# A change to a kernel

A Trainium2 kernel in raw Bass. Each change is traced through the code before it is run; then its result is given, and at the end why.

## The inputs

From the reference program:

~~~python
kernel_name = 'mk_seq_postln_d1_jaxref_r8_88e634'
~~~

The reference program's inputs, by name, type and shape:

~~~text
L0_attn_hidden_states: float32 [4, 512, 256]
L0_attn_Wq: float32 [256, 256]
L0_attn_Wk: float32 [256, 256]
L0_attn_Wv: float32 [256, 256]
L0_attn_Wb: float32 [256, 8]
L0_attn_conv_q: float32 [256, 4]
L0_attn_conv_k: float32 [256, 4]
L0_attn_conv_v: float32 [256, 4]
L0_attn_norm_w: float32 [32]
L0_attn_Wo: float32 [256, 256]
L0_ffn_Wr: float32 [256, 8]
L0_ffn_Wg: float32 [8, 256, 176]
L0_ffn_Wu: float32 [8, 256, 176]
L0_ffn_Wd: float32 [8, 176, 256]
~~~

## The kernel

This version passes the check below. Parts that the changes do not touch are left out, as marked.

~~~python
from contextlib import ExitStack
import concourse.bass as bass
from concourse import mybir
F32 = mybir.dt.float32
F32R = mybir.dt.float32r
I32 = mybir.dt.int32
ALU = mybir.AluOpType
ACT = mybir.ActivationFunctionType
AX = mybir.AxisListType
P = 128
B, T, D = 4, 512, 256
H, DH, TAPS = 8, 32, 4
HG, HL = 2, 4
C = 32
NC = T // C
G = HG * NC
KT = D // P
TT = T // P
E, I, TOP = 8, 176, 2
F = E * I
FT = F // P
BANK = 512
L2_EPS, RMS_EPS, LN_EPS = 1e-6, 1e-5, 1e-5
# ... lines 24 to 30 stand in the diff
    return ap.rearrange("p (g i) -> p g i", i=C)
def along(ap, n):
# ... lines 33 to 39 stand in the diff
        return ctx.enter_context(nc.semaphore(name))
    with ctx:
# ... lines 42 to 46 left out
        wd_hi, wd_lo = (sb(f"wd_{s}", [P, FT, D], F32R) for s in ("hi", "lo"))
# ... lines 48 to 51 left out
        ident = sb("ident", [P, P])
        eye = sb("eye", [P, C])
        causal = sb("causal", [P, C])
        before = sb("before", [P, E, E])
        xT_hi, xT_lo = (sb(f"xT_{s}", [P, KT, T], F32R) for s in ("hi", "lo"))
        y = sb("y", [P, 3, HG * T])
        tok = sb("tok", [P, 3, G * C])
# ... lines 59 to 76 stand in the diff
        h = sb("h", [P, F])
        hT_hi, hT_lo = (sb(f"hT_{s}", [P, 2, 4, P], F32R) for s in ("hi", "lo"))
        stats2, mv2 = sb("stats2", [P, TT, 6]), sb("mv2", [P, TT, 2])
# ... lines 80 to 96 stand in the diff
        of_hi, of_lo = (w[:].rearrange("p k t -> p (k t)") for w in (xT_hi, xT_lo))
        yout = x2
# ... lines 99 to 105 left out
        PIECES = list(pieces())
        slots = [h[:, k * KT * 2 * I:(k + 1) * KT * 2 * I] for k in range(2)]
        def slot(j):
            hi = PIECES[j][0]
            n = hi.shape[1] * hi.shape[2]
# ... lines 111 to 117 stand in the diff
        py = ctx.enter_context(nc.psum_tensor("py", [P, BANK], F32))
        paf = pa[:].rearrange("p r n -> p (r n)")
        pa64 = paf.rearrange("p (g n) -> p g n", n=2 * C)
        names = """ld_x ld_res ld_small ld_w ld_slot0 ld_slot1 st_out
# ... lines 122 to 125 left out
            mm3_done qe_done pu_done mt_done bdM_done qet_done bdQe_done s_done rec_done o_ready
# ... lines 127 to 144 stand in the diff
                sp.dma_start(out[bass.ds(b, 1), :, :].rearrange("o (t p) n -> p (o t) n", p=P), yout[:]).then_inc(s["st_out"], 16)
            load_x(0)
# ... lines 147 to 157 left out
            for j, (hi, lo, src, n) in enumerate(PIECES):
                if j >= 2:
                    sp.wait_ge(s["stage_free"], j - 1)
                if j < E:
                    for half, w in enumerate(src):
# ... lines 163 to 177 stand in the diff
        def _(pe):
            def three(dst, a_hi, a_lo, b_hi, b_lo, first, last):
                pe.matmul(dst, a_hi, b_hi, start=first, stop=False)
                pe.matmul(dst, a_hi, b_lo, start=False, stop=False)
                return pe.matmul(dst, a_lo, b_hi, start=False, stop=last)
# ... lines 183 to 189 stand in the diff
                    last.then_inc(s["xT_ready"], 1)
            def projections(b):
                pe.wait_ge(s["xT_lo_done"], KT * (b + 1))
                for n in range(7):
# ... lines 194 to 196 left out
                    for k in range(KT):
                        if n == 0:
                            a, c = wb_hi[:, k, :], wb_lo[:, k, :]
                        else:
                            j, hg = divmod(n - 1, HG)
                            a, c = (w[:, k, j, hg * P:(hg + 1) * P] for w in (w_hi, w_lo))
# ... lines 203 to 215 stand in the diff
                pe.wait_ge(s["bdT_done"], b + 1)
# ... lines 217 to 220 left out
                pe.wait_ge(s["bdKt_done"], b + 1)
                for r in range(4):
                    pe.wait_ge(s["wu_done"], 4 * b + r + 1)
# ... lines 224 to 230 stand in the diff
                    pe.wait_ge(s["n_done"], 4 * b + r + 1)
# ... lines 232 to 238 stand in the diff
                for c in range(1, NC - 1):
                    pe.wait_ge(s["s_done"], (NC - 1) * b + c)
                    for hg in range(HG):
# ... lines 242 to 247 stand in the diff
                for hg in range(HG):
                    for c in range(NC):
                        last = pe.matmul(pa[:, 2 + hg, c * C:(c + 1) * C], bd2[:, hg * NC + c, :, :].rearrange("p h i -> p (h i)"), S[:, hg, c, :], start=True, stop=True)
                    last.then_inc(s["o_ready"], 1)
            def out_projection(b):
                pe.wait_ge(s["otok_done"], HG * (b + 1))
                pe.wait_ge(s["of_lo_done"], b + 1)
                for t in range(TT):
                    for hg in range(HG):
                        at = hg * T + t * P
                        last = three(pa[:, t, 0:D], of_hi[:, at:at + P], of_lo[:, at:at + P], wo_hi[:, hg, :], wo_lo[:, hg, :], hg == 0, hg == HG - 1)
                    last.then_inc(s["wo_ready"], 1)
            def router(b):
# ... lines 261 to 266 left out
                for t in range(TT):
                    for k in range(KT):
# ... lines 269 to 332 stand in the diff
                for q in range(HL):
                    rows = slice(q * C, q * C + C)
# ... lines 335 to 342 stand in the diff
            def taps_and_silu(b):
                act.wait_ge(s["proj_free"], 7 * b + 1)
                act.activation(blocks_of_beta(th), btr.rearrange("p (c r) -> p r c", r=C)[:, 0:HG, :], ACT.Tanh, scale=0.5).then_inc(s["th_done"], 1)
                for j in range(3):
                    for hg in range(HG):
                        n = HG * j + hg
                        act.wait_ge(s["proj_ready"], 7 * b + n + 2)
                        act.activation(y[:, j, hg * T:(hg + 1) * T], pa[:, (n + 3) % 4, :], ACT.Copy,
                                       scale=taps[:, j, hg, TAPS - 1:TAPS]).then_inc(s["tap_done"], 1)
# ... lines 352 to 357 stand in the diff
            def silu(b, j):
# ... lines 359 to 372 stand in the diff
                    act.wait_ge(s["mm2_done"], 4 * b + r + 1)
                    act.activation(WU[:, 8 * r:8 * r + 8, :], pa64[:, 8 * r:8 * r + 8, :], ACT.Copy).then_inc(s["wu_done"], 1)
                for r in range(4):
                    act.wait_ge(s["m_done"], 4 * b + r + 1)
                    act.activation(Nst[:, 8 * r:8 * r + 8, :], pa64[:, 8 * r:8 * r + 8, C:2 * C], ACT.Copy).then_inc(s["n_done"], 1)
                act.wait_ge(s["mm4_done"], 4 * (b + 1))
                act.wait_ge(s["pm_done"], b + 1)
# ... lines 380 to 386 stand in the diff
                act.wait_ge(s["qet_done"], b + 1)
                spread(bd2, QeT, s["bdQe_done"])
# ... lines 389 to 394 stand in the diff
                if b is not FIRST:
                    act.wait_ge(s["gu_ready"], TT * E * b)
                for k in range(KT):
                    act.wait_ge(s["x2T_ready"], KT * b + k + 1)
# ... lines 399 to 417 stand in the diff
            def high_parts(part):
# ... lines 419 to 440 stand in the diff
                k_rs, q_rs = rs[:, 0:G], rs[:, G:2 * G]
                pool.wait_ge(s["rs_done"], b + 1)
                pool.tensor_tensor(blocks(kn), blocks(tok[:, 0, :]), along(k_rs, C), ALU.mult).then_inc(s["norm_done"], 1)
                pool.wait_ge(s["norm_done"], 4 * b + 1)
                pool.tensor_tensor(R[:, :, 0:C], blocks(kn), along(nbeta[:], C), ALU.mult).then_inc(s["norm_done"], 1)
                pool.tensor_tensor(blocks(qn), blocks(tok[:, 1, :]), along(q_rs, C), ALU.mult).then_inc(s["norm_done"], 1)
                pool.wait_ge(s["tok_done"], 3 * (b + 1))
                pool.tensor_tensor(R[:, :, C:2 * C], blocks(tok[:, 2, :]), along(beta[:], C), ALU.mult).then_inc(s["norm_done"], 1)
            def mask_p(b):
                pool.wait_ge(s["pt_done"], b + 1)
# ... lines 451 to 457 stand in the diff
            def settled(ins):
                own[0] += 1
                ins.then_inc(s["pool_a"], 1)
# ... lines 461 to 468 left out
            pool.affine_select(out=before[:], in_=before[:], compare_op=ALU.is_gt, fill=0.0, base=0, pattern=[[1, E], [-1, E]], channel_multiplier=0).then_inc(s["const_ok"], 1)
            def low_parts(part):
# ... lines 471 to 487 stand in the diff
                def __init__(self, semaphore, per_batch):
                    self.sem, self.per, self.n, self.b = semaphore, per_batch, 0, 0
                def begin(self, b, n=0):
                    self.b, self.n = b, n
                def __call__(self, ins):
                    self.n += 1
                    ins.then_inc(self.sem, 1)
# ... lines 495 to 501 stand in the diff
                o(dve.tensor_scalar(i, i, -1.0, MAGIC, ALU.mult, ALU.add))
# ... lines 503 to 512 left out
            def moments(o, st, m, var):
                o(dve.tensor_tensor(m[:, :, 0], st[:, :, 1], st[:, :, 4], ALU.add))
                o(dve.tensor_tensor(m[:, :, 1], st[:, :, 1], st[:, :, 4], ALU.subtract))
                o(dve.tensor_tensor(var, st[:, :, 2], st[:, :, 5], ALU.add))
                o.wait()
                o(dve.tensor_scalar(var, var, 1.0 / D, LN_EPS, ALU.mult, ALU.add))
                o(dve.scalar_tensor_tensor(m[:, :, 1], m[:, :, 1], 0.25, m[:, :, 1], ALU.mult, ALU.mult))
                o(dve.tensor_scalar(m[:, :, 0], m[:, :, 0], 0.5, None, ALU.mult))
                o.wait()
# ... lines 522 to 528 stand in the diff
            def convolve(b):
                dve.wait_ge(s["proj_ready"], 7 * b + 1)
                dve.transpose(btr, pa[:, 2, :]).then_inc(s["proj_free"], 1)
                for j in range(3):
                    last = [0, 0]
                    for shift in range(1, TAPS):
                        for hg in range(HG):
                            n = HG * j + hg
# ... lines 537 to 580 stand in the diff
                own(dve.tensor_copy(X[:, C::2 * C + 2], A[:, C::2 * C + 2]))
                size = 2
                while size < C:
                    pairs = C // (2 * size)
                    rows = min(size, 8)
# ... lines 586 to 591 stand in the diff
                                at = slice(hi + r0, hi + r0 + rows)
                                if half == 0:
                                    left, right = A3[:, at, lo:hi], X3[:, lo:hi, lo:hi]
                                else:
# ... lines 596 to 601 stand in the diff
                                o3 = Y3(k, size)[:, r0:r0 + rows, :] if half == 0 else X3[:, hi + r0:hi + r0 + rows, lo:hi]
# ... lines 603 to 608 stand in the diff
                    dve.wait_ge(s["mm4_done"], 4 * b + r + 1)
                    gs = slice(8 * r, 8 * r + 8)
# ... lines 611 to 617 stand in the diff
                    dve.tensor_tensor(blocks(Qe)[:, gs, :], pa64[:, gs, 0:C], blocks(qn)[:, gs, :], ALU.add).then_inc(s["qe_done"], 1)
# ... lines 619 to 625 left out
                for c in range(1, NC - 1):
# ... lines 627 to 645 stand in the diff
                dve.wait_ge(s["ld_res"], 16 * (b + 1))
                if b is not FIRST:
# ... lines 648 to 656 left out
                for t in range(TT):
                    if t == TT - 1:
# ... lines 659 to 668 stand in the diff
                    dve.wait_ge(s["x2T_hi_done"], KT * b + k + 1)
                    dve.tensor_tensor(x2T_lo[:, k, :], pa[:, k, :], wide(x2T_hi[:, k, :]), ALU.subtract).then_inc(s["x2T_lo_done"], 1)
# ... lines 671 to 680 left out
                own.wait()
# ... lines 682 to 695 stand in the diff
                own(dve.tensor_reduce(row[:, 1, :], rank[:], AX.X, ALU.add))
                own.wait()
# ... lines 698 to 722 stand in the diff
                    for u in range(TT):
                        ins = dve.tensor_scalar(yout[:, u, :], yout[:, u, :], mv2[:, u, 0:1], rs2[:, u:u + 1], ALU.subtract, ALU.mult)
# ... lines 725 to 751 left out
            dve.tensor_tensor(w_lo[:], stage, wide(w_hi[:]), ALU.subtract)
            dve.tensor_tensor(wr_lo[:], wr_raw[:], wide(wr_hi[:]), ALU.subtract)
# ... lines 754 to 784 stand in the diff
# ... lines 785 to 796 left out
~~~

## The check

Each version is built for the chip and then run in the instruction-level simulator with its race detector on. The run must end, and the outputs must be finite and agree with the reference within bounds. A version can fail by a data race, a semaphore race, a deadlock, NaN or inf, wrong values, a read of memory that it has not written, or a refusal by the build. The simulator fills memory that was never written with NaN and refuses most reads of bytes that still belong to an earlier tile.

## Change 1, to the kernel above

~~~diff
--- before.py
+++ after.py
@@ -24,7 +24,8 @@
 MAGIC = float(0x5F3759DF)
 HT_CHUNKS = [(0, 4), (4, 8), (8, FT)]
 NHT = len(HT_CHUNKS)
-DVE_ATTENTION, DVE_EXPERTS = 145, 25
+STEPS = TT * E + 4
+DVE_PREPARE, DVE_MIX, DVE_EXPERTS = 28, 117, 25
 def wide(ap):
     return ap.bitcast(F32)
 def blocks(ap):
@@ -33,7 +34,7 @@
     return ap.unsqueeze(2).broadcast_to((ap.shape[0], ap.shape[1], n))
 def build(nc, x, wq, wk, wv, wb, cq, ck, cv, norm_w, wo, wr, wg, wu, wd, out):
     ctx = ExitStack()
-    FIRST = 0
+    FIRST, LAST = 0, B - 1
     def sb(name, shape, dt=F32):
         return ctx.enter_context(nc.sbuf_tensor(name, shape, dt))
     def sem(name):
@@ -59,18 +60,19 @@
         big = sb("big", [P, 2 * G * C])
         bd1 = sb("bd1", [P, G, HL, C])
         bd2 = sb("bd2", [P, G, HL, C])
+        zb = sb("zb", [P, G * C])
         R = sb("R", [P, G, 2 * C])
         A = sb("A", [P, C * C])
         X = sb("X", [P, C * C])
-        Y = sb("Y", [P, 256])
         beta, nbeta, th = sb("beta", [P, G]), sb("nbeta", [P, G]), sb("th", [P, G])
         ss, rs, rt = sb("ss", [P, 2 * G]), sb("rs", [P, 2 * G]), sb("rt", [P, 2 * G])
         ri = sb("ri", [P, 2 * G], I32)
+        so, ro, to = sb("so", [P, G]), sb("ro", [P, G]), sb("to", [P, G])
+        io = sb("io", [P, G], I32)
         x2 = sb("x2", [P, TT, D])
         stats, mv = sb("stats", [P, TT, 6]), sb("mv", [P, TT, 2])
         x2T_hi, x2T_lo = (sb(f"x2T_{s}", [P, KT, T], F32R) for s in ("hi", "lo"))
         lg, pr = sb("lg", [P, TT, E]), sb("pr", [P, TT, E])
-        pair, tie = sb("pair", [P, TT, E, E]), sb("tie", [P, TT, E, E])
         rank, cw = sb("rank", [P, TT, E]), sb("cw", [P, TT, E])
         row = sb("row", [P, 4, TT])
         sg = sb("sg", [P, 2, I])
@@ -80,17 +82,19 @@
         va2, rs2, rt2 = sb("va2", [P, TT]), sb("rs2", [P, TT]), sb("rt2", [P, TT])
         ri2 = sb("ri2", [P, TT], I32)
         xin = y[:, 0, :].rearrange("p (t n) -> p t n", t=TT)
-        knf, QeT = y[:, 0, :], y[:, 0, :]
-        pt, otok = y[:, 1, :], y[:, 1, :]
-        TTr, on = y[:, 2, :], y[:, 2, :]
-        kn, Mx, of = tok[:, 0, :], tok[:, 0, :], tok[:, 0, :]
-        qn, Qe = tok[:, 1, :], tok[:, 1, :]
-        Mt = tok[:, 2, :]
-        xres = tok[:, 2, :].rearrange("p (t n) -> p t n", t=TT)
-        btr, sq, prod = big[:, 0:T], big[:], big[:]
+        sq = y[:].rearrange("p j n -> p (j n)")
+        btr = y[:, 2, 0:T]
+        xres = y[:, 2, :].rearrange("p (t n) -> p t n", t=TT)
+        kn, TTr, Mx, QeT = (tok[:, 0, :] for _ in range(4))
+        qn, Qe = (tok[:, 1, :] for _ in range(2))
+        knf, pt = (tok[:, 2, :] for _ in range(2))
+        Mt, otok, of = (zb[:] for _ in range(3))
+        Y = zb[:, 0:256]
+        pair, tie = (zb[:, j * TT * E * E:(j + 1) * TT * E * E].rearrange("p (t e f) -> p t e f", t=TT, e=E) for j in range(2))
         rhs1 = big[:].rearrange("p (g n) -> p g n", n=2 * C)
+        prod = big[:]
         Nst, PU = (big[:, j * G * C:(j + 1) * G * C].rearrange("p (g n) -> p g n", n=C) for j in range(2))
-        sqo = big[:, G * C:2 * G * C]
+        on, sqo = big[:, 0:G * C], big[:, G * C:2 * G * C]
         x1 = big[:, 0:TT * D].rearrange("p (t n) -> p t n", t=TT)
         WU = R
         S = A[:].rearrange("p (r c n) -> p r c n", r=HG, c=NC)
@@ -111,7 +115,16 @@
             return slots[j % 2][:, 0:n].rearrange("p (t n) -> p t n", t=hi.shape[1])
         def loaded(j):
             return 16 * sum(2 if i < E else 1 for i in range(j % 2, j + 1, 2))
-        BETWEEN = [range(0, 4), range(4, 8), range(8, 11), range(11, 14)]
+        BETWEEN = [range(0, 2), range(2, 6), range(6, 10), range(10, 14)]
+        def earlier(b, k):
+            return not isinstance(b, int) or b >= k
+        TRANSPOSE_AT = {4: (0, 0), 7: (0, 1), 1: (1, 2)}
+        DOWN_AT = {5: (0, 0), 0: (1, 1), 2: (1, 2)}
+        def due(table, n):
+            t, e = divmod(n, E)
+            if e in table and 0 <= t - table[e][0] < TT:
+                return t - table[e][0], table[e][1]
+            return None
         pa = ctx.enter_context(nc.psum_tensor("pa", [P, 4, BANK], F32))
         pg = [ctx.enter_context(nc.psum_tensor(f"pg{i}", [P, BANK], F32)) for i in range(2)]
         ph = ctx.enter_context(nc.psum_tensor("ph", [P, BANK], F32))
@@ -127,18 +140,23 @@
             otok_done sqo_done ro_done on_done of_done of_hi_done of_lo_done wo_ready x1_done pm_done down_done x2_done
             x2T_ready x2T_hi_done x2T_lo_done lg_ready lm_done exp_done cw_done
             gu_ready silu2_done h_done hT_ready hT_hi_done hT_lo_done y1_done out_ok
-            dve_a dve_m pool_a""".split()
+            dve_p dve_a dve_m pool_a""".split()
         s = {n: sem(n) for n in names}
+        def steps(step, first, last):
+            if step:
+                for n in range(first, last):
+                    step(n)
         block = ctx.enter_context(nc.Block())
         stage_loads = E + 1
         @block.sync
         def _(sp):
             def load_x(b):
                 if b is not FIRST:
-                    sp.wait_ge(s["bdQe_done"], b)
+                    sp.wait_ge(s["rs_done"], b)
                 sp.dma_start(xin[:], x[bass.ds(b, 1), :, :].rearrange("o (t p) n -> p (o t) n", p=P)).then_inc(s["ld_x"], 16)
             def load_res(b):
-                sp.wait_ge(s["bdM_done"], b + 1)
+                if b is not LAST:
+                    sp.wait_ge(s["tok_done"], 3 * (b + 2))
                 sp.dma_start(xres[:], x[bass.ds(b, 1), :, :].rearrange("o (t p) n -> p (o t) n", p=P)).then_inc(s["ld_res"], 16)
             def store(b):
                 sp.wait_ge(s["out_ok"], (b + 1))
@@ -163,15 +181,17 @@
                         sp.dma_start(slot(j)[:, :, half * I:(half + 1) * I], w.rearrange("(t p) n -> p t n", p=P)).then_inc(s[f"ld_slot{j % 2}"], 16)
                 else:
                     sp.dma_start(slot(j), src.rearrange("(t p) n -> p t n", p=P)).then_inc(s[f"ld_slot{j % 2}"], 16)
-                if j == BETWEEN[2][-1]:
-                    load_res(0)
-            load_x(1)
-            with sp.Fori(1, B - 1) as b:
+                if j == 1:
+                    load_x(1)
+            load_res(0)
+            load_x(2)
+            with sp.Fori(1, B - 2) as b:
+                load_res(b)
+                load_x(b + 2)
                 store(b - 1)
+            for b in range(B - 2, B):
                 load_res(b)
-                load_x(b + 1)
-            store(B - 2)
-            load_res(B - 1)
+                store(b - 1)
             store(B - 1)
             sp.wait_ge(s["st_out"], 16 * B)
         @block.tensor
@@ -183,7 +203,9 @@
             def x_transposes(b):
                 pe.wait_ge(s["ld_x"], 16 * (b + 1))
                 if b is not FIRST:
-                    pe.wait_ge(s["cw_done"], b)
+                    pe.wait_ge(s["proj_free"], 7 * b)
+                if earlier(b, 2):
+                    pe.wait_ge(s["cw_done"], b - 1)
                 for k in range(KT):
                     for t in range(TT):
                         last = pe.transpose(pa[:, k, t * P:(t + 1) * P], xin[:, t, k * P:(k + 1) * P], ident[:])
@@ -203,13 +225,16 @@
                         last = three(dst, a, c, xT_hi[:, k, :], xT_lo[:, k, :], k == 0, k == KT - 1)
                     last.then_inc(s["proj_ready"], 1)
             def gram(b):
-                pe.wait_ge(s["proj_free"], 7 * (b + 1))
+                if b is not LAST:
+                    pe.wait_ge(s["proj_free"], 7 * (b + 2))
+                else:
+                    pe.wait_ge(s["cw_done"], b)
                 pe.wait_ge(s["rhs1_done"], b + 1)
                 pe.wait_ge(s["bdK_done"], b + 1)
                 for g in range(G):
                     last = pe.matmul(pa64[:, g, :], bd1[:, g, :, :].rearrange("p h i -> p (h i)"), rhs1[:, g, :], start=True, stop=True)
                 last.then_inc(s["mm1_done"], 1)
-            def solve(b, between):
+            def solve(b):
                 pe.wait_ge(s["norm_done"], 4 * (b + 1))
                 pe.wait_ge(s["A_done"], b + 1)
                 pe.wait_ge(s["pt_done"], b + 1)
@@ -224,7 +249,6 @@
                     for g in range(8 * r, 8 * r + 8):
                         last = pe.matmul(pa64[:, g, :], bd2[:, g, :, :].rearrange("p h i -> p (h i)"), WU[:, g, :], start=True, stop=True)
                     last.then_inc(s["mm4_done"], 1)
-                between()
                 pe.wait_ge(s["bdP_done"], b + 1)
                 for r in range(4):
                     pe.wait_ge(s["m_done"], 4 * b + r + 1)
@@ -232,7 +256,7 @@
                     for g in range(8 * r, 8 * r + 8):
                         last = pe.matmul(pa64[:, g, :], bd2[:, g, :, :].rearrange("p h i -> p (h i)"), WU[:, g, :], start=True, stop=True)
                     last.then_inc(s["mm3_done"], 1)
-            def recurrence(b):
+            def recurrence(b, step):
                 pe.wait_ge(s["qe_done"], 4 * (b + 1))
                 pe.wait_ge(s["pu_done"], 4 * (b + 1))
                 pe.wait_ge(s["bdM_done"], b + 1)
@@ -242,6 +266,7 @@
                         at = (c % 2) * HG * C + hg * C
                         last = pe.matmul(pa[:, 0, at:at + C], bd1[:, hg * NC + c, :, :].rearrange("p h i -> p (h i)"), S[:, hg, c, :], start=True, stop=True)
                     last.then_inc(s["rec_done"], 1)
+                    step(c)
             def outputs(b):
                 pe.wait_ge(s["bdQe_done"], b + 1)
                 pe.wait_ge(s["s_done"], (NC - 1) * (b + 1))
@@ -269,64 +294,60 @@
                         a, c = (w[:, k, t * P:(t + 1) * P] for w in (x2T_hi, x2T_lo))
                         last = three(pa[:, 2, t * E:(t + 1) * E], a, c, wr_hi[:, k, :], wr_lo[:, k, :], k == 0, k == KT - 1)
                 last.then_inc(s["lg_ready"], 1)
-            def experts(m, t):
-                for e in range(E):
-                    n = t * E + e
+            def transposes(m, t, j):
+                f0, f1 = HT_CHUNKS[j]
+                if t or j:
+                    pe.wait_ge(s["hT_lo_done"], NHT * (TT * m + t) + j)
+                pe.wait_ge(s["h_done"], TT * E * m + t * E + (f1 * P - 1) // I + 1)
+                for f in range(f0, f1):
+                    last = pe.transpose(ph[:, (f - f0) * P:(f - f0 + 1) * P], h[:, f * P:(f + 1) * P], ident[:])
+                last.then_inc(s["hT_ready"], 1)
+            def down(m, t, j):
+                if j == 0 and t:
+                    pe.wait_ge(s["y1_done"], TT * m + t)
+                pe.wait_ge(s["hT_lo_done"], NHT * (TT * m + t) + j + 1)
+                at = (NHT * t + j) % 2
+                f0, f1 = HT_CHUNKS[j]
+                for f in range(f0, f1):
+                    last = three(py[:, 0:D], hT_hi[:, at, f - f0, :], hT_lo[:, at, f - f0, :], wd_hi[:, f, :], wd_lo[:, f, :], f == 0, f == FT - 1)
+                last.then_inc(s["down_done"], 1)
+            def experts(m, n):
+                t, e = divmod(n, E)
+                if t < TT:
                     if n >= 2:
                         pe.wait_ge(s["h_done"], TT * E * m + n - 1)
                     for k in range(KT):
                         a, c = (w[:, k, t * P:(t + 1) * P] for w in (x2T_hi, x2T_lo))
                         last = three(pg[e % 2][:, 0:2 * I], a, c, gu_hi[:, k, e, :], gu_lo[:, k, e, :], k == 0, k == KT - 1)
                     last.then_inc(s["gu_ready"], 1)
-                pe.wait_ge(s["h_done"], TT * E * m + (t + 1) * E)
-                before_chunks = NHT * (TT * m + t)
-                def transposes(j):
-                    f0, f1 = HT_CHUNKS[j]
-                    if t or j:
-                        pe.wait_ge(s["hT_lo_done"], before_chunks + j)
-                    for f in range(f0, f1):
-                        last = pe.transpose(ph[:, (f - f0) * P:(f - f0 + 1) * P], h[:, f * P:(f + 1) * P], ident[:])
-                    last.then_inc(s["hT_ready"], 1)
-                def down(j):
-                    pe.wait_ge(s["hT_lo_done"], before_chunks + j + 1)
-                    at = (NHT * t + j) % 2
-                    f0, f1 = HT_CHUNKS[j]
-                    for f in range(f0, f1):
-                        last = three(py[:, 0:D], hT_hi[:, at, f - f0, :], hT_lo[:, at, f - f0, :], wd_hi[:, f, :], wd_lo[:, f, :], f == 0, f == FT - 1)
-                    last.then_inc(s["down_done"], 1)
-                transposes(0)
-                transposes(1)
-                if t:
-                    pe.wait_ge(s["y1_done"], TT * m + t)
-                down(0)
-                transposes(2)
-                down(1)
-                down(2)
+                if due(TRANSPOSE_AT, n):
+                    transposes(m, *due(TRANSPOSE_AT, n))
+                if due(DOWN_AT, n):
+                    down(m, *due(DOWN_AT, n))
+            def body(b, prepares, step):
+                if prepares:
+                    x_transposes(b + 1)
+                    projections(b + 1)
+                steps(step, 0, 2)
+                gram(b)
+                steps(step, 2, 18)
+                solve(b)
+                recurrence(b, lambda c: steps(step, 17 + c, 18 + c) if c < 11 else None)
+                outputs(b)
+                steps(step, 28, STEPS)
+                out_projection(b)
+                router(b)
             pe.wait_ge(s["const_ok"], 1)
             pe.wait_ge(s["split_ok"], 1)
             x_transposes(0)
             projections(0)
-            gram(0)
-            solve(0, lambda: None)
-            recurrence(0)
-            outputs(0)
-            out_projection(0)
+            body(0, True, None)
             pe.wait_ge(s["split_ok"], 2)
-            router(0)
-            with pe.Fori(1, B) as b:
-                x_transposes(b)
-                projections(b)
-                experts(b - 1, 0)
-                gram(b)
-                experts(b - 1, 1)
-                experts(b - 1, 2)
-                solve(b, lambda: experts(b - 1, 3))
-                recurrence(b)
-                outputs(b)
-                out_projection(b)
-                router(b)
-            for t in range(TT):
-                experts(B - 1, t)
+            with pe.Fori(1, B - 1) as b:
+                body(b, True, lambda n: experts(b - 1, n))
+            body(B - 1, False, lambda n: experts(B - 2, n))
+            for n in range(STEPS):
+                experts(B - 1, n)
         @block.scalar
         def _(act):
             def spread(dst, src, done):
@@ -335,8 +356,8 @@
                     last = act.activation(dst[rows, :, q, :], blocks(src[rows]), ACT.Copy)
                 last.then_inc(done, 1)
             def x_split(b):
-                if b is not FIRST:
-                    act.wait_ge(s["wo_ready"], TT * b)
+                if earlier(b, 2):
+                    act.wait_ge(s["wo_ready"], TT * (b - 1))
                 for k in range(KT):
                     act.wait_ge(s["xT_ready"], KT * b + k + 1)
                     act.activation(xT_hi[:, k, :], pa[:, k, :], ACT.Copy).then_inc(s["xT_hi_done"], 1)
@@ -352,6 +373,7 @@
                     if j:
                         silu(b, j - 1)
                 silu(b, 2)
+            def squares(b):
                 for j in range(2):
                     act.wait_ge(s["tok_done"], 3 * b + j + 1)
                     act.activation(sq[:, j * 1024:(j + 1) * 1024], tok[:, j, :], ACT.Square).then_inc(s["sq_done"], 1)
@@ -359,14 +381,15 @@
                 act.wait_ge(s["proj_free"], 7 * b + 1 + HG * (j + 1))
                 act.activation(y[:, j, :], y[:, j, :], ACT.Silu).then_inc(s["silu_done"], 1)
             def spread_k(b):
+                act.wait_ge(s["knf_done"], b + 1)
+                spread(bd1, knf, s["bdK_done"])
+            def spread_k_tokens(b):
                 act.wait_ge(s["norm_done"], 4 * b + 1)
                 spread(bd2, kn, s["bdKt_done"])
-                act.wait_ge(s["knf_done"], b + 1)
-                spread(bd1, knf, s["bdK_done"])
             def take_p(b):
                 act.wait_ge(s["A_done"], b + 1)
                 act.activation(blocks(pt), pa64[:, :, C:2 * C], ACT.Copy).then_inc(s["pt_done"], 1)
-            def take_solved(b, between):
+            def take_solved(b):
                 act.wait_ge(s["TT_done"], b + 1)
                 spread(bd1, TTr, s["bdT_done"])
                 for r in range(4):
@@ -380,7 +403,6 @@
                 spread(bd2, pt, s["bdP_done"])
                 act.wait_ge(s["mt_done"], b + 1)
                 spread(bd1, Mt, s["bdM_done"])
-                between(3)
                 for r in range(4):
                     act.wait_ge(s["qe_done"], 4 * b + r + 1)
                     act.activation(PU[:, 8 * r:8 * r + 8, :], pa64[:, 8 * r:8 * r + 8, C:2 * C], ACT.Copy).then_inc(s["pu_done"], 1)
@@ -389,6 +411,7 @@
             def normalise_o(b):
                 act.wait_ge(s["otok_done"], HG * (b + 1))
                 act.activation(sqo, otok, ACT.Square).then_inc(s["sqo_done"], 1)
+            def take_of(b):
                 act.wait_ge(s["of_done"], b + 1)
                 act.activation(of_hi, of, ACT.Copy).then_inc(s["of_hi_done"], 1)
             def x2_split(b):
@@ -399,19 +422,21 @@
                     act.activation(x2T_hi[:, k, :], pa[:, k, :], ACT.Copy).then_inc(s["x2T_hi_done"], 1)
                 act.wait_ge(s["lm_done"], b + 1)
                 act.activation(pr[:], lg[:], ACT.Exp).then_inc(s["exp_done"], 1)
-            def experts(m, t):
-                for e in range(E):
-                    n = t * E + e
+            def experts(m, n):
+                t, e = divmod(n, E)
+                if t < TT:
                     if n >= 2:
                         act.wait_ge(s["h_done"], TT * E * m + n - 1)
                     act.wait_ge(s["gu_ready"], TT * E * m + n + 1)
                     act.activation(sg[:, e % 2, :], pg[e % 2][:, 0:I], ACT.Silu).then_inc(s["silu2_done"], 1)
-                for j, (f0, f1) in enumerate(HT_CHUNKS):
-                    n = NHT * t + j
-                    if n >= 2:
-                        act.wait_ge(s["down_done"], NHT * TT * m + n - 1)
-                    act.wait_ge(s["hT_ready"], NHT * TT * m + n + 1)
-                    act.activation(hT_hi[:, n % 2, 0:f1 - f0, :], ph[:, 0:(f1 - f0) * P].rearrange("p (f n) -> p f n", n=P), ACT.Copy).then_inc(s["hT_hi_done"], 1)
+                if due(TRANSPOSE_AT, n):
+                    t, j = due(TRANSPOSE_AT, n)
+                    f0, f1 = HT_CHUNKS[j]
+                    k = NHT * t + j
+                    if k >= 2:
+                        act.wait_ge(s["down_done"], NHT * TT * m + k - 1)
+                    act.wait_ge(s["hT_ready"], NHT * TT * m + k + 1)
+                    act.activation(hT_hi[:, k % 2, 0:f1 - f0, :], ph[:, 0:(f1 - f0) * P].rearrange("p (f n) -> p f n", n=P), ACT.Copy).then_inc(s["hT_hi_done"], 1)
             def blocks_of_beta(ap):
                 return ap[:].rearrange("p (r c) -> p r c", r=HG)
             act.wait_ge(s["zero_ok"], 1)
@@ -419,22 +444,39 @@
                 for j in BETWEEN[part]:
                     act.wait_ge(s[f"ld_slot{j % 2}"], loaded(j))
                     act.activation(PIECES[j][0], slot(j), ACT.Copy).then_inc(s["mul_done"], 1)
-            def attention(b, between):
-                x_split(b)
-                taps_and_silu(b)
-                between(0)
+            def body(b, prepares, step):
+                if prepares:
+                    x_split(b + 1)
                 spread_k(b)
+                if prepares:
+                    taps_and_silu(b + 1)
+                spread_k_tokens(b)
+                steps(step, 0, 2)
                 take_p(b)
-                between(1)
-                between(2)
-                take_solved(b, between)
+                steps(step, 2, 18)
+                if step is None:
+                    high_parts(1)
+                    high_parts(2)
+                take_solved(b)
+                steps(step, 18, 28)
+                if prepares:
+                    squares(b + 1)
+                if step is None:
+                    high_parts(3)
                 normalise_o(b)
+                steps(step, 28, STEPS)
+                take_of(b)
                 x2_split(b)
-            attention(0, high_parts)
-            with act.Fori(1, B) as b:
-                attention(b, lambda t: experts(b - 1, t))
-            for t in range(TT):
-                experts(B - 1, t)
+            x_split(0)
+            taps_and_silu(0)
+            squares(0)
+            high_parts(0)
+            body(0, True, None)
+            with act.Fori(1, B - 1) as b:
+                body(b, True, lambda n: experts(b - 1, n))
+            body(B - 1, False, lambda n: experts(B - 2, n))
+            for n in range(STEPS):
+                experts(B - 1, n)
         @block.gpsimd
         def _(pool):
             def normalise(b):
@@ -451,7 +493,7 @@
                 pool.tensor_tensor(blocks(pt), blocks(pt), causal[:].unsqueeze(1).broadcast_to((P, G, C)), ALU.mult).then_inc(s["pm_done"], 1)
             def normalise_o(b):
                 pool.wait_ge(s["ro_done"], b + 1)
-                pool.tensor_tensor(blocks(on), blocks(otok), along(rs[:, 0:G], C), ALU.mult).then_inc(s["on_done"], 1)
+                pool.tensor_tensor(blocks(on), blocks(otok), along(ro[:], C), ALU.mult).then_inc(s["on_done"], 1)
                 pool.wait_ge(s["of_hi_done"], b + 1)
                 pool.tensor_tensor(of_lo, of, wide(of_hi), ALU.subtract).then_inc(s["of_lo_done"], 1)
             own = [0]
@@ -471,17 +513,21 @@
                 for j in BETWEEN[part]:
                     pool.wait_ge(s["mul_done"], j + 1)
                     pool.tensor_tensor(PIECES[j][1], slot(j), wide(PIECES[j][0]), ALU.subtract).then_inc(s["stage_free"], 1)
+            def body(b, prepares, first=False):
+                mask_p(b)
+                if first:
+                    low_parts(1)
+                    low_parts(2)
+                    low_parts(3)
+                normalise_o(b)
+                if prepares:
+                    normalise(b + 1)
             normalise(0)
             low_parts(0)
-            mask_p(0)
-            low_parts(1)
-            low_parts(2)
-            low_parts(3)
-            normalise_o(0)
-            with pool.Fori(1, B) as b:
-                normalise(b)
-                mask_p(b)
-                normalise_o(b)
+            body(0, True, True)
+            with pool.Fori(1, B - 1) as b:
+                body(b, True)
+            body(B - 1, False)
         @block.vector
         def _(dve):
             class Own:
@@ -495,7 +541,7 @@
                     return self.n
                 def wait(self, k=None):
                     dve.wait_ge(self.sem, self.per * self.b + (self.n if k is None else k))
-            own, own_m = Own(s["dve_a"], DVE_ATTENTION), Own(s["dve_m"], DVE_EXPERTS)
+            own_p, own, own_m = Own(s["dve_p"], DVE_PREPARE), Own(s["dve_a"], DVE_MIX), Own(s["dve_m"], DVE_EXPERTS)
             def rsqrt(o, a, i, t, r, done=None, scale=None):
                 o(dve.tensor_scalar(i, a.bitcast(I32), 1, None, ALU.logical_shift_right))
                 o.wait()
@@ -522,7 +568,7 @@
                 o(dve.tensor_tensor(var, var, m[:, :, 1], ALU.add))
                 o.wait()
             def x_split(b):
-                own.begin(b)
+                own_p.begin(b)
                 for k in range(KT):
                     dve.wait_ge(s["xT_hi_done"], KT * b + k + 1)
                     dve.tensor_tensor(xT_lo[:, k, :], pa[:, k, :], wide(xT_hi[:, k, :]), ALU.subtract).then_inc(s["xT_lo_done"], 1)
@@ -537,44 +583,47 @@
                             if shift == 1:
                                 dve.wait_ge(s["tap_done"], 6 * b + n + 1)
                             else:
-                                own.wait(last[hg])
+                                own_p.wait(last[hg])
                             at = y[:, j, hg * T + shift:(hg + 1) * T]
                             ins = dve.scalar_tensor_tensor(at, pa[:, (n + 3) % 4, 0:T - shift], taps[:, j, hg, TAPS - 1 - shift:TAPS - shift], at, ALU.mult, ALU.add)
                             if shift == TAPS - 1:
                                 ins.then_inc(s["proj_free"], 1)
                             else:
-                                last[hg] = own(ins)
+                                last[hg] = own_p(ins)
                     if j == 0:
                         dve.wait_ge(s["th_done"], b + 1)
-                        own(dve.tensor_scalar(beta[:], th[:], 0.5, 0.5, ALU.mult, ALU.add))
-                        own(dve.tensor_scalar(nbeta[:], th[:], -0.5, -0.5, ALU.mult, ALU.add))
-                    if j:
-                        to_tokens(b, j - 1)
-                to_tokens(b, 2)
+                        own_p(dve.tensor_scalar(beta[:], th[:], 0.5, 0.5, ALU.mult, ALU.add))
+                        own_p(dve.tensor_scalar(nbeta[:], th[:], -0.5, -0.5, ALU.mult, ALU.add))
+            def norms(b):
+                if earlier(b, 1):
+                    dve.wait_ge(s["bdQe_done"], b)
+                for j in range(3):
+                    to_tokens(b, j)
                 for j in range(2):
                     dve.wait_ge(s["sq_done"], 2 * b + j + 1)
-                    k = own(dve.tensor_reduce(ss[:, j * G:(j + 1) * G], blocks(sq[:, j * 1024:(j + 1) * 1024]), AX.X, ALU.add))
-                own.wait()
-                own(dve.tensor_scalar(ss[:], ss[:], L2_EPS, None, ALU.add))
-                own.wait()
-                rsqrt(own, ss[:], ri[:], rt[:], rs[:])
+                    k = own_p(dve.tensor_reduce(ss[:, j * G:(j + 1) * G], blocks(sq[:, j * 1024:(j + 1) * 1024]), AX.X, ALU.add))
+                own_p.wait()
+                own_p(dve.tensor_scalar(ss[:], ss[:], L2_EPS, None, ALU.add))
+                own_p.wait()
+                rsqrt(own_p, ss[:], ri[:], rt[:], rs[:])
                 dve.tensor_scalar(rs[:, G:2 * G], rs[:, G:2 * G], float(DH) ** -0.5, None, ALU.mult).then_inc(s["rs_done"], 1)
+                assert own_p.n == DVE_PREPARE, own_p.n
             def to_tokens(b, j):
                 dve.wait_ge(s["silu_done"], 3 * b + j + 1)
                 dve.transpose(tok[:, j, :], y[:, j, :]).then_inc(s["tok_done"], 1)
+            def k_to_channels(b):
+                own.begin(b)
+                dve.wait_ge(s["norm_done"], 4 * (b + 1))
+                dve.transpose(knf, kn).then_inc(s["knf_done"], 1)
             def to_channels(b):
-                dve.wait_ge(s["norm_done"], 4 * b + 1)
-                dve.transpose(knf, kn).then_inc(s["knf_done"], 1)
-                dve.wait_ge(s["norm_done"], 4 * b + 2)
                 own(dve.transpose(rhs1[:, :, 0:C], R[:, :, 0:C]))
-                dve.wait_ge(s["norm_done"], 4 * b + 3)
                 dve.transpose(rhs1[:, :, C:2 * C], blocks(qn)).then_inc(s["rhs1_done"], 1)
             A3, X3 = (m[:].rearrange("p (i j) -> p i j", j=C) for m in (A, X))
             def cube(at, rows, size):
                 return prod[:, at:at + rows * size * size].rearrange("p (i c j) -> p i c j", c=size, j=size)
             def Y3(k, size):
                 return Y[:, k * size * size:(k + 1) * size * size].rearrange("p (i j) -> p i j", j=size)
-            def invert(b):
+            def invert(b, step):
                 dve.wait_ge(s["mm1_done"], b + 1)
                 dve.transpose(A[:].rearrange("p (i j) -> p i j", j=C), pa64[:, :, 0:C].rearrange("p g i -> p i g")).then_inc(s["A_done"], 1)
                 dve.wait_ge(s["A_done"], b + 1)
@@ -586,6 +635,7 @@
                     each = rows * size * size
                     for half in range(2):
                         for r0 in range(0, size, rows):
+                            step()
                             own.wait()
                             for k in range(pairs):
                                 lo, hi = 2 * k * size, (2 * k + 1) * size
@@ -596,6 +646,7 @@
                                     left, right = X3[:, at, hi:hi + size], Y3(k, size)
                                 k4 = (P, rows, size, size)
                                 own(dve.tensor_tensor(cube(k * each, rows, size), left.unsqueeze(2).broadcast_to(k4), right.rearrange("p j c -> p c j").unsqueeze(1).broadcast_to(k4), ALU.mult))
+                            step()
                             own.wait()
                             for k in range(pairs):
                                 lo, hi = 2 * k * size, (2 * k + 1) * size
@@ -603,6 +654,7 @@
                                 own(dve.tensor_reduce(o3, cube(k * each, rows, size), AX.X, ALU.add))
                     size *= 2
                 own.wait()
+                dve.wait_ge(s["bdKt_done"], b + 1)
                 dve.transpose(blocks(TTr).rearrange("p g i -> p i g"), X3[:]).then_inc(s["TT_done"], 1)
             def take_m(b):
                 for r in range(4):
@@ -611,7 +663,7 @@
                     dve.tensor_tensor(blocks(Mx)[:, gs, :], pa64[:, gs, 0:C], eye[:].unsqueeze(1).broadcast_to((P, 8, C)), ALU.add).then_inc(s["m_done"], 1)
                 dve.wait_ge(s["m_done"], 4 * (b + 1))
                 dve.transpose(Mt, Mx).then_inc(s["mt_done"], 1)
-            def recurrence(b):
+            def recurrence(b, step):
                 for r in range(4):
                     dve.wait_ge(s["mm3_done"], 4 * b + r + 1)
                     gs = slice(8 * r, 8 * r + 8)
@@ -627,19 +679,22 @@
                     dve.wait_ge(s["rec_done"], (NC - 2) * b + c)
                     at = (c % 2) * HG * C
                     dve.tensor_tensor(S[:, :, c + 1, :], pa[:, 0, at:at + HG * C].rearrange("p (r n) -> p r n", r=HG), N4[:, :, c, :], ALU.add).then_inc(s["s_done"], 1)
-            def attention_out(b):
+                    step(c)
+            def take_output(b):
                 for hg in range(HG):
                     dve.wait_ge(s["o_ready"], HG * b + hg + 1)
                     dve.wait_ge(s["pu_done"], 4 * (b + 1))
                     gs = slice(hg * NC, (hg + 1) * NC)
                     dve.tensor_tensor(blocks(otok)[:, gs, :], pa[:, 2 + hg, :].rearrange("p (c n) -> p c n", n=C), PU[:, gs, :], ALU.add).then_inc(s["otok_done"], 1)
+            def normalise_o(b):
                 dve.wait_ge(s["sqo_done"], b + 1)
-                own(dve.tensor_reduce(ss[:, 0:G], blocks(sqo), AX.X, ALU.add))
-                own.wait()
-                own(dve.tensor_scalar(ss[:, 0:G], ss[:, 0:G], 1.0 / DH, RMS_EPS, ALU.mult, ALU.add))
-                own.wait()
-                rsqrt(own, ss[:, 0:G], ri[:, 0:G], rt[:, 0:G], rs[:, 0:G])
-                dve.tensor_copy(rt[:, 0:1], ss[:, 0:1]).then_inc(s["ro_done"], 1)
+                own(dve.tensor_reduce(so[:, 0:G], blocks(sqo), AX.X, ALU.add))
+                own.wait()
+                own(dve.tensor_scalar(so[:, 0:G], so[:, 0:G], 1.0 / DH, RMS_EPS, ALU.mult, ALU.add))
+                own.wait()
+                rsqrt(own, so[:, 0:G], io[:, 0:G], to[:, 0:G], ro[:, 0:G])
+                dve.tensor_copy(to[:, 0:1], so[:, 0:1]).then_inc(s["ro_done"], 1)
+            def o_to_channels(b):
                 dve.wait_ge(s["on_done"], b + 1)
                 dve.transpose(of, on).then_inc(s["of_done"], 1)
             def layer_norm(b):
@@ -659,10 +714,10 @@
                         dve.wait_ge(s["x1_done"], b + 1)
                     own(dve.bn_stats(stats[:, t, :], x1[:, t, :]))
                 own.wait()
-                moments(own, stats, mv, ss[:, 0:TT])
-                rsqrt(own, ss[:, 0:TT], ri[:, 0:TT], rt[:, 0:TT], rs[:, 0:TT])
+                moments(own, stats, mv, so[:, 0:TT])
+                rsqrt(own, so[:, 0:TT], io[:, 0:TT], to[:, 0:TT], ro[:, 0:TT])
                 for t in range(TT):
-                    ins = dve.tensor_scalar(x2[:, t, :], x1[:, t, :], mv[:, t, 0:1], rs[:, t:t + 1], ALU.subtract, ALU.mult)
+                    ins = dve.tensor_scalar(x2[:, t, :], x1[:, t, :], mv[:, t, 0:1], ro[:, t:t + 1], ALU.subtract, ALU.mult)
                 ins.then_inc(s["x2_done"], 1)
             def route(b):
                 for k in range(KT):
@@ -682,14 +737,14 @@
                 own(dve.tensor_tensor(pr[:], pr[:], row[:, 2, :].unsqueeze(2).broadcast_to(k3), ALU.mult))
                 own.wait()
                 mine, other = pr[:].unsqueeze(3).broadcast_to(k4), pr[:].unsqueeze(2).broadcast_to(k4)
-                own(dve.tensor_tensor(pair[:], other, mine, ALU.is_gt))
-                own(dve.tensor_tensor(tie[:], other, mine, ALU.is_equal))
-                own.wait()
-                own(dve.tensor_tensor(tie[:], tie[:], before[:].unsqueeze(1).broadcast_to(k4), ALU.mult))
-                own.wait()
-                own(dve.tensor_tensor(pair[:], pair[:], tie[:], ALU.add))
-                own.wait()
-                own(dve.tensor_reduce(rank[:], pair[:], AX.X, ALU.add))
+                own(dve.tensor_tensor(pair, other, mine, ALU.is_gt))
+                own(dve.tensor_tensor(tie, other, mine, ALU.is_equal))
+                own.wait()
+                own(dve.tensor_tensor(tie, tie, before[:].unsqueeze(1).broadcast_to(k4), ALU.mult))
+                own.wait()
+                own(dve.tensor_tensor(pair, pair, tie, ALU.add))
+                own.wait()
+                own(dve.tensor_reduce(rank[:], pair, AX.X, ALU.add))
                 own.wait()
                 own(dve.scalar_tensor_tensor(rank[:], rank[:], TOP - 0.5, pr[:], ALU.is_lt, ALU.mult))
                 own.wait()
@@ -698,25 +753,30 @@
                 own(dve.reciprocal(row[:, 2, :], row[:, 1, :]))
                 own.wait()
                 dve.tensor_tensor(cw[:], rank[:], row[:, 2, :].unsqueeze(2).broadcast_to(k3), ALU.mult).then_inc(s["cw_done"], 1)
-                assert own.n == DVE_ATTENTION, own.n
-            def experts(m, t):
-                if t == 0:
+                assert own.n == DVE_MIX, own.n
+            def experts(m, n):
+                t, e = divmod(n, E)
+                if n == 0:
                     own_m.begin(m)
                     dve.wait_ge(s["cw_done"], m + 1)
-                else:
-                    dve.wait_ge(s["hT_ready"], NHT * (TT * m + t))
-                for e in range(E):
-                    dve.wait_ge(s["silu2_done"], TT * E * m + t * E + e + 1)
+                if t < TT:
+                    if t:
+                        dve.wait_ge(s["hT_ready"], NHT * (TT * m + t - 1) + min(((e + 1) * I - 1) // (4 * P) + 1, NHT))
+                    dve.wait_ge(s["silu2_done"], TT * E * m + n + 1)
                     dve.scalar_tensor_tensor(h[:, e * I:(e + 1) * I], pg[e % 2][:, I:2 * I], cw[:, t, e:e + 1], sg[:, e % 2, :], ALU.mult, ALU.mult).then_inc(s["h_done"], 1)
-                for j, (f0, f1) in enumerate(HT_CHUNKS):
-                    dve.wait_ge(s["hT_hi_done"], NHT * (TT * m + t) + j + 1)
-                    at = (NHT * t + j) % 2
-                    dve.tensor_tensor(hT_lo[:, at, 0:f1 - f0, :], ph[:, 0:(f1 - f0) * P].rearrange("p (f n) -> p f n", n=P), wide(hT_hi[:, at, 0:f1 - f0, :]), ALU.subtract).then_inc(s["hT_lo_done"], 1)
-                dve.wait_ge(s["down_done"], NHT * (TT * m + t + 1))
-                dve.tensor_tensor(yout[:, t, :], py[:, 0:D], x2[:, t, :], ALU.add).then_inc(s["y1_done"], 1)
-                dve.wait_ge(s["y1_done"], TT * m + t + 1)
-                own_m(dve.bn_stats(stats2[:, t, :], yout[:, t, :]))
-                if t == TT - 1:
+                if due(TRANSPOSE_AT, n):
+                    t, j = due(TRANSPOSE_AT, n)
+                    f0, f1 = HT_CHUNKS[j]
+                    k = NHT * t + j
+                    dve.wait_ge(s["hT_hi_done"], NHT * TT * m + k + 1)
+                    dve.tensor_tensor(hT_lo[:, k % 2, 0:f1 - f0, :], ph[:, 0:(f1 - f0) * P].rearrange("p (f n) -> p f n", n=P), wide(hT_hi[:, k % 2, 0:f1 - f0, :]), ALU.subtract).then_inc(s["hT_lo_done"], 1)
+                if n % E == 3 and n > E:
+                    t = n // E - 1
+                    dve.wait_ge(s["down_done"], NHT * (TT * m + t + 1))
+                    dve.tensor_tensor(yout[:, t, :], py[:, 0:D], x2[:, t, :], ALU.add).then_inc(s["y1_done"], 1)
+                    dve.wait_ge(s["y1_done"], TT * m + t + 1)
+                    own_m(dve.bn_stats(stats2[:, t, :], yout[:, t, :]))
+                if n == STEPS - 1:
                     own_m.wait()
                     moments(own_m, stats2, mv2, va2[:])
                     rsqrt(own_m, va2[:], ri2[:], rt2[:], rs2[:])
@@ -754,31 +814,46 @@
             dve.tensor_tensor(wo_lo[:], stage_o, wide(wo_hi[:]), ALU.subtract)
             dve.tensor_tensor(wb_lo[:], wb_wide[:], wide(wb_hi[:]), ALU.subtract).then_inc(s["split_ok"], 1)
             dve.wait_ge(s["split_ok"], 1)
-            def attention(b, between):
-                x_split(b)
-                convolve(b)
-                between(0)
+            def body(b, prepares, step):
+                k_to_channels(b)
+                if prepares:
+                    x_split(b + 1)
                 to_channels(b)
-                invert(b)
-                between(1)
-                between(2)
+                if prepares:
+                    convolve(b + 1)
+                steps(step, 0, 2)
+                place = iter(range(2, 18))
+                def within_inversion():
+                    n = next(place, None)
+                    if step and n is not None:
+                        step(n)
+                invert(b, within_inversion)
+                for n in place:
+                    steps(step, n, n + 1)
                 take_m(b)
-                between(3)
-                recurrence(b)
-                attention_out(b)
+                recurrence(b, lambda c: steps(step, 17 + c, 18 + c) if c < 11 else None)
+                if prepares:
+                    norms(b + 1)
+                take_output(b)
+                normalise_o(b)
+                steps(step, 28, STEPS)
+                o_to_channels(b)
+                if step is None:
+                    dve.wait_ge(s["stage_free"], len(PIECES))
+                    dve.tensor_copy(rs2[:, 0:1], va2[:, 0:1]).then_inc(s["split_ok"], 1)
                 layer_norm(b)
                 route(b)
-            def nothing(t):
-                if t == 3:
-                    dve.wait_ge(s["stage_free"], E + 1)
-                    dve.tensor_copy(rs2[:, 0:1], va2[:, 0:1]).then_inc(s["split_ok"], 1)
             dve.memset(va2[:], 0.0).then_inc(k0, 1)
             dve.wait_ge(k0, 4)
-            attention(0, nothing)
-            with dve.Fori(1, B) as b:
-                attention(b, lambda t: experts(b - 1, t))
-            for t in range(TT):
-                experts(B - 1, t)
+            x_split(0)
+            convolve(0)
+            norms(0)
+            body(0, True, None)
+            with dve.Fori(1, B - 1) as b:
+                body(b, True, lambda n: experts(b - 1, n))
+            body(B - 1, False, lambda n: experts(B - 2, n))
+            for n in range(STEPS):
+                experts(B - 1, n)
 NAMES = ["hidden_states", "Wq", "Wk", "Wv", "Wb", "conv_q", "conv_k", "conv_v", "norm_w", "Wo"]
 _INS = [f"L0_attn_{n}" for n in NAMES] + [f"L0_ffn_{n}" for n in ("Wr", "Wg", "Wu", "Wd")]
 def kernel(**inputs):
~~~

### Trace

1. The hunks in order.
 - Constants: `DVE_PREPARE, DVE_MIX` = 28, 117; `STEPS = TT * E + 4` = 36; `LAST`.
 - Buffers: new `zb`, `so/ro/to/io`; `sq`, `btr` and `xres` move onto `y`; `TTr`, `QeT`, `knf`, `pt` onto `tok`; `Mt`, `otok`, `of`, `Y`, `pair` and `tie` onto `zb`; `on` onto `big`.
 - `BETWEEN` is recut; `TRANSPOSE_AT`, `DOWN_AT` and semaphore `dve_p` are added.
 - SP: `load_x` waits on `rs_done`, `load_res` on `tok_done` unless `LAST`; the load and store order is new.
 - PE, ACT, DVE: the front of batch b+1 runs inside `body(b)`, with experts of b-1 as 36 steps.
 - Pool: `normalise(b + 1)` follows `normalise_o(b)`, which now reads `ro`.

2. Counts. 28 + 117 = 145, the old `DVE_ATTENTION`. `own_p` takes 12 convolve increments, 2 beta increments, 2 reduces, 1 add and `rsqrt`. The same chain of `own` calls is divided in two, and `begin` is called once per half. The total agrees.

3. `tok`. Can `norms(b+1)` overwrite `tok` while batch b still needs it? It writes all three planes. `if earlier(b, 1): dve.wait_ge(s["bdQe_done"], b)` with argument b+1 demands b+1, meaning ACT has spread `QeT`. That spread follows the `pt` spread on ACT, and `Qe` is read by DVE's transpose into `QeT`, which ACT waited for through `qet_done`. All planes are free.

4. `sq` on `y[:,0:2]`. ACT writes plane j after `tok_done` >= 3b+j+1, so the transpose out of that plane is finished. `load_x(b+1)` waits for `rs_done` >= b+1, which follows the reduces through `own_p.wait()`. PE reads `xin` before `xT_ready`, and ACT's taps write `y` only after `proj_ready`. Closed.

5. PSUM `pa`. `x_transposes(b+1)` waits `proj_free` 7(b+1) and, for b+1 >= 2, `cw_done` >= b. `gram(b)` waits `proj_free` 7(b+2) or, on the last batch, `cw_done` 3. The projections and the routed attention therefore take turns in the banks.

6. Can the interleaved experts deadlock? First trip, t = 0: PE at n=4 transposes chunk 0 and needs h_done 511//176+1 = 3. At n=7 it needs 1023//176+1 = 6; at n=9 it needs 8. DVE for t=1 needs `hT_ready` 1 at e=0 and e=1, 2 at e=2, 3 at e=5; PE raises the third at n=9, before e=5. `down(1,0)` at n=13 needs `y1_done` 1, which DVE gives at n=11. ACT at n=12 has k=3 and needs `down_done` 2, given at n=8. Last trip: `down(3,2)` at n=34, and DVE takes `y1` at n=35 and finishes. The recurrence serves n=18 to 27 for c=1 to 10. No cycle appears.

7. Weight pieces. `BETWEEN` covers 0..13. SP stops after j=1 at `load_x(1)` until `rs_done` 1, which needs only batch 0's front. ACT's parts 1 and 2 follow `take_p(0)`, and Pool's `low_parts(1)` follows `mask_p(0)`, which needs `pt_done` 1. DVE waits for `stage_free` 14 before `split_ok` 2. It progresses.

8. SP's residual loads, run by hand with B = 4, LAST = 3. `load_res(0)` waits tok_done 6. `load_x(2)`. `Fori(1, 2)` gives b=1: `load_res(1)` waits 9, `load_x(3)`, `store(0)` waits out_ok 1. Then the Python loop: `load_res(2)` waits 12, `store(1)` waits out_ok 2, `load_res(3)`, `store(2)`, then `store(3)`.
 For batches 0 to 2 the wait 3(b+2) is `norms(b+1)` in `body(b)`. There DVE has passed `layer_norm(b-1)` and the transpose out of `y[:,2]`. Those loads are ordered.

9. What holds back `load_res(3)`? `if b is not LAST:` skips the only wait in the function. The preceding command is `store(1)`, whose `sp.wait_ge(s["out_ok"], (b + 1))` demands 2. Where is that raised? Experts of batch 1 run in `body(2)`, since `with dve.Fori(1, B - 1)` covers b=1 and 2 with `experts(b - 1, n)`. The DVE order in `body(2)` is `normalise_o(2)`, `steps(step, 28, STEPS)` (out_ok reaches 2 at n=35), `o_to_channels(2)`, `layer_norm(2)`.

10. So is `y[:,2]` still live at out_ok 2? `layer_norm(2)` waits `ld_res` >= 48 and reads `xres`, batch 2's residual in `y[:,2,:]`. It also needs the output projection, which needs `of_done` 3 from DVE's `o_to_channels(2)`, issued after step 35, and then ACT, Pool and PE. SP, once released at out_ok 2, issues the store and at once the DMA of `x[3]` into the same `y[:,2,:]`. No wait on `x1_done`, `x2_done` or anything later stands between them.

11. Could a store completion close it? SP waits on `st_out` only at the end. A DVE wait on `st_out` would hold DVE back, not the load, and would widen the window. The DVE lines left out inside `layer_norm` cannot make SP wait. The load's write and DVE's read of `xres` are unordered; with the long chain of step 10 the write may well land first, giving batch 2 the residual of batch 3.

12. A companion effect: `load_res(2)` and `load_res(3)` share `ld_res`, and SP does not wait for the first to land. The Trainium skill's DMA page states that DMAs on one queue are not ordered in completion and that a shared semaphore's count can be filled by the later transfer. So the two writes to `y[:,2]` are unordered too, and the wait for 48 could be met by mixed increments. In timing, load 2 is issued at tok_done 12, long before out_ok 2, so the overlap with the read is the stronger event.

13. Remaining places. `otok` and `of` on `zb`: `sqo` and `on` are finished before `of` is written, through `on_done`. `Y` is last read in the inversion before `Mt` is written. `pair` and `tie` follow `of_lo_done` through the projection. `TTr` waits `bdKt_done`. `ro` is rewritten in `layer_norm` after `on_done`. These close.

14. Forecast: the rest of the pipeline holds, but `load_res(3)` writes the residual buffer with nothing ordering it after `layer_norm(2)`'s read. The race exists on every schedule, and the detector should report it before outputs are compared. The shared count on `ld_res` ranks second as a semaphore race, and wrong values would follow if neither were flagged.

Verdict before the run: it fails with a data race (chance of passing: 4 in 100).

### Result

The version failed with a data race.

~~~text
RaceCondition: Single-core race (core 0)
WRITE(y) without proper synchronization with prior op WRITE(y) that updates ld_res to 48, but this WRITE only waited on ld_res >= 32. Both are SDMA packets (numbered per (queue, engine) ring, over the whole run, in the order their producers registered them): prior is packets on HWDGE queue of SP (qSPDynamicHW) engines 0,1,2,3,4,5,6,7,8,9,10,11,12,13,14,15 (#42 on engine 0); current is packets on HWDGE queue of SP (qSPDynamicHW) engines 0,1,2,3,4,5,6,7,8,9,10,11,12,13,14,15 (#44 on engine 0): same ring (engine 0), but no packet from #42 up to (not including) #44 carries DMB or WB, and a bit on  [cut]
Prior Instruction I-120 :  SP DMACopy wait:S[tok_done]>=12 out=[dt.float32@y_set+2048:[[3072, 128], [256, 4], [1, 256]]] in=[dt.float32@in_L0_attn_hidden_states_set+262144:[[256, 128], [32768, 4], [1, 256]]] queue=qSPDynamicHW mode=Copy oob_is_err=True cce_op=AluOpType.bypass single_packet=False ant_dge_precooked=True  update:S[ld_res]+=16
Current Instruction I-123 :  SP DMACopy out=[dt.float32@y_set+2048:[[3072, 128], [256, 4], [1, 256]]] in=[dt.float32@in_L0_attn_hidden_states_set+393216:[[256, 128], [32768, 4], [1, 256]]] queue=qSPDynamicHW mode=Copy oob_is_err=True cce_op=AluOpType.bypass single_packet=False ant_dge_precooked=True  update:S[ld_res]+=16
~~~

## Trying a fix

Steps 9 to 12 found this. I-123 is `load_res(3)` and prior I-120 is `load_res(2)`, released at `tok_done` 12; step 12 names this write pair. The current write inherited only `ld_res` 32, not 48. Waiting for `layer_norm(2)` orders both its read and I-120. The message is cut.

~~~diff
--- before.py
+++ after.py
@@ -158,4 +158,6 @@
                 if b is not LAST:
                     sp.wait_ge(s["tok_done"], 3 * (b + 2))
+                else:
+                    sp.wait_ge(s["x2_done"], b)
                 sp.dma_start(xres[:], x[bass.ds(b, 1), :, :].rearrange("o (t p) n -> p (o t) n", p=P)).then_inc(s["ld_res"], 16)
             def store(b):
~~~

`x2_done` reaches 3 at the end of `layer_norm(2)`, after DVE waited for `ld_res` 48 and read `xres`, so `load_res(3)` follows both the earlier write and the read. No cycle arises: load 2 and `store(1)` are issued before the wait, and `layer_norm(3)` alone needs load 3. The remaining risk is another fault this first one hid, in the many moved buffers or in left-out lines. Chance of passing: 85 in 100.

The patched version passed the check.

The pass confirms that `x2_done` >= 3 closes the reported pair, without a deadlock; the patched version was not run on a chip. It cures the fault and keeps the change. The wait is somewhat later than the residual read needs. That the read comes before `x2_done` rests partly on left-out additions in `layer_norm`.

## Why change 1 failed

A write that follows another write is not ordered by their sharing a ring. The message and the Trainium skill's DMA page agree on this: sharing the queue is no substitute for awaiting the full completion count, directly or through another engine's wait, before the next DMA is issued. `store(1)` supplied no such wait, since DVE raises `out_ok` to 2 before `layer_norm(2)`.

Before the change, `xres` lay on `tok[:, 2, :]`, and `sp.wait_ge(s["bdM_done"], b + 1)` in `load_res` protected it. For batch 3 it demanded 4, which comes after `layer_norm(2)`.

A chip would be harmed too: batch 3's rows can replace batch 2's residual before it is read (not run).

The trace in hindsight. Steps 9 and 12 decided it and hold: the first found the unguarded load, the second the pair of writes. Two rankings did not match the report. Step 12 called the overlap with the read "the stronger event", but the message names write against write. Step 14 ranked the shared count second, "as a semaphore race"; the run reported no semaphore race, but a data race on the two writes. The recounted numbers hold: 3, 6 and 8 for `h_done`; 12, 48 and 2 for SP and DVE. Step 2's total of 28 rests on the left-out body of `rsqrt`. The patched version's pass supports the findings of step 6 on deadlock and of steps 3, 4 and 13 on aliasing, for the simulator only.

To carry over. When a wait on a reused DMA destination is made conditional for the last trip, find what the waits that the issuing engine still makes before it really imply, and check that both the previous load's full completion count and its last reader come earlier.
